# A change to a kernel

A Trainium2 kernel in raw Bass. Each change is traced through the code before it is run; then its result is given, and at the end why.

## The inputs

The reference program's inputs, by name, type and shape:

~~~text
x: float32 [100000, 128]
src: int32 [25000]
dst: int32 [25000]
edge_attr_4: float32 [25000, 4]
edge_attr_8: float32 [25000, 8]
edge_type_8: int32 [25000]
edge_weight: float32 [25000]
node_vec1: float32 [100000, 1]
node_vec1_n2: float32 [100000, 1]
L0_gnn_weight: float32 [128, 128]
L0_gnn_bias: float32 [128]
L1_gnn_W1: float32 [128, 128]
L1_gnn_b1: float32 [128]
L1_gnn_Wg: float32 [128, 128]
L1_gnn_att_src: float32 [1, 4, 32]
L1_gnn_att_dst: float32 [1, 4, 32]
L1_gnn_bias_g: float32 [128]
L1_gnn_W2: float32 [128, 128]
L1_gnn_b2: float32 [128]
L2_gnn_hyperedge_weight: float32 [20000]
L2_gnn_W: float32 [128, 128]
L2_gnn_b: float32 [128]
L3_gnn_w1_s: float32 [32, 32]
L3_gnn_w1_v: float32 [32, 32]
L3_gnn_Wfc1: float32 [8, 64]
L3_gnn_Wfc2: float32 [64, 128]
L3_gnn_w2_s: float32 [2, 32, 32]
L3_gnn_w2_v: float32 [2, 32, 32]
~~~

## The kernel

This version passes the check below. Parts that the changes do not touch are left out, as marked.

~~~python
import math
from contextlib import ExitStack
import concourse.bass as bass
from concourse import mybir
N, E, D = 100000, 25000, 128
M = 20000
H, C = 4, 32
MUL, NSC, HID = 32, 8, 64
P = 128
TILES = math.ceil(E / P)
EP = TILES * P
F = 256
LANES = EP // F
GROUP = 4
NG = TILES // GROUP
GE = GROUP * P
UNROLL = 4
ROW = 132
COL_A, COL_B, COL_HW, COL_DV = 128, 129, 130, 131
SPARE = UNROLL * GROUP * P
TABLE = N + 1 + SPARE
REC = 16
R_SRC, R_DST, R_W, R_LAST, R_A4, R_A8 = 0, 1, 2, 3, 4, 8
# ... lines 24 to 28 left out
BIG_NUM = 1.0e30
# ... lines 30 to 44 left out
        self.step, self.place = step, place
        self.g = step * UNROLL + place
        self.slot = place % 2
    def use(self, slots=2):
        return self.step * (UNROLL // slots) + self.place // slots
    def before(self, n=1):
        carry = -((self.place - n) // UNROLL)
        return Group(self.step - carry if carry else self.step, (self.place - n) % UNROLL)
    def after(self):
        return Group(self.step + 1, 0) if self.place == UNROLL - 1 else Group(self.step, self.place + 1)
    def from_(self, n):
        return not isinstance(self.g, int) or self.g >= n
def group(g):
    return Group(g // UNROLL, g % UNROLL)
# ... lines 59 to 68 left out
    def wait(self, eng, name, G):
        k = G.place % self.n
        base = self.start[name] * len(range(k, NG, self.n))
        eng.wait_ge(self.sems[k], (G.use(self.n) + 1) * self.loops[name] + base)
# ... lines 73 to 75 left out
class Order:
    def __init__(self, eng, sem):
        self.eng, self.sem, self.base, self.off = eng, sem, 0, 0
    def done(self, ins):
        self.off += 1
        ins.then_inc(self.sem, 1)
        return self.off
    def need(self, at):
        self.eng.wait_ge(self.sem, self.base + at)
    def link(self, ins):
        self.need(self.done(ins))
def for_groups(eng, body, order=None):
# ... lines 88 to 96 left out
        for place in range(UNROLL):
# ... lines 98 to 101 left out
        order.base, order.off = 0, first + (NG // UNROLL - 1) * UNROLL * steady
    assert NG % UNROLL == 1
    body(group(NG - 1))
def build_gnn(nc, x, src, dst, edge_attr_4, edge_attr_8, edge_weight, node_vec1, node_vec1_n2,
# ... lines 106 to 111 left out
    rec_d = nc.dram_tensor("rec_d", (EP, REC), fp32).ap()
    keys_dram = {k: nc.dram_tensor(f"keys_{k}", (EP + 2,), fp32).ap() for k in ("dst", "src")}
    flags_dram = {k: nc.dram_tensor(f"flags_{k}", (EP,), bf16).ap() for k in ("dst", "clip", "src")}
# ... lines 115 to 121 stand in the diff
        def sb(name, shape, dt=fp32):
# ... lines 123 to 129 stand in the diff
        rec_s = sb("rec_s", [P, TILES * 4])
        sc_s = sb("sc_s", [P, TILES * 4])
        sc_d = sb("sc_d", [P, TILES * 4])
        al = sb("al", [P, TILES * H])
        key_col = {k: sb(f"key_{k}", [P, TILES]) for k in ("dst", "src")}
        last_col = sb("last_col", [P, TILES])
        cnt_col = sb("cnt_col", [P, TILES])
        steps_down = sb("steps_down", [1, 1], i32)
        wt_col = sb("wt_col", [P, TILES])
        hsc_col = sb("hsc_col", [P, TILES])
# ... lines 140 to 144 left out
        pos = sb("pos", [P, F], i32)
        one = sb("one", [1, P])
        zero_col = sb("zero_col", [P, 1])
        exp_warm = sb("exp_warm", [P, 1])
# ... lines 149 to 163 stand in the diff
        rec_st = big[:, 0:4096]
        src_i, dst_i = big[:, 4096:4352].bitcast(i32), big[:, 4352:4608].bitcast(i32)
# ... lines 166 to 177 left out
        LB = NV + 3 * PER_LANE
        left_rows = big[0:LEFT, LB:LB + ROW]
        zeros = big[:, LB + ROW:LB + ROW + SPARE // P * ROW]
# ... lines 181 to 197 stand in the diff
        asked, answered = sem("pe_asked"), sem("pe_answered")
        pads_ready, raw_in, rec_ready, raw_stored = sem("pads_ready"), sem("raw_in"), sem("rec_ready"), sem("raw_stored")
# ... lines 200 to 204 left out
        left_in, left_sum, left_out = sem("left_in"), sem("left_sum"), sem("left_out")
        keys_ready, keys_stored, keys_in = sem("keys_ready"), sem("keys_stored"), sem("keys_in")
# ... lines 207 to 209 left out
        exp_asked, exp_done = sem("exp_asked"), sem("exp_done")
        stage = sem("stage_done")
# ... lines 212 to 217 stand in the diff
        def of_rows(name):
            return recs_in if name == "BY_DST" else rows_in
        def load_unsorted(eng):
            eng.wait_ge(flag_ready, 1)
            return eng.value_load(steps_down[0:1, 0:1], min_val=0, max_val=1)
        paced = sem("paced")
        def plain(eng):
            eng.sem_inc(paced, 1)
# ... lines 226 to 232 left out
        GAT = loop_sems("gat", "var dev taken norm h hT hTs hh kept logits")
        MAPS = loop_sems("maps", "step ranked counted signed onehot placed")
        GATSUM = loop_sems("gatsum", "h turned chained biased z delta kept")
        HYP = loop_sems("hyp", "var dev taken norm h turned chained he hes")
        HYPSUM = loop_sems("hypsum", "onehot placed turned chained delta kept at atT atTs fc fcs w ws wide")
# ... lines 238 to 240 left out
        h_stored = Slots([sem(f"h_stored{k}") for k in range(2)], [("GAT", 16)])
        h_in = Slots([sem(f"h_in{k}") for k in range(UNROLL)], [("GATSUM", 16)])
        d1_stored = Slots([sem(f"d1_stored{k}") for k in range(2)], [("GATSUM", 16)])
        s2_stored = Slots([sem(f"s2_stored{k}") for k in range(UNROLL)], [("HYPSUM", 16)])
        d1_in = Slots([sem(f"d1_in{k}") for k in range(2)], [("TP", 16)])
        hes_stored = Slots([sem(f"he_stored{k}") for k in range(2)], [("HYP", 16)])
        w_stored = Slots([sem(f"w_stored{k}") for k in range(2)], [("HYPSUM", 16)])
# ... lines 248 to 254 left out
        def ring(start, size, n=2, dt=fp32):
            out = [work[:, start + k * size:start + (k + 1) * size] for k in range(n)]
            return [o.bitcast(dt) for o in out] if dt != fp32 else out
        W8 = 2 * GROUP
        rows_r = ring(0, GROUP * ROW, UNROLL)
        hst_r = ring(8544, 512)
        in_r = ring(0, 512, UNROLL)
        small = ring(2144, 128)
        v_r = ring(2400, 512)
        h_r = ring(3424, 512)
        keys_r = ring(4448, 512, UNROLL)
        flag_r = [k.bitcast(bf16)[:, 0:512] for k in keys_r]
        uT_r = ring(7536, 512)
        diag_r = ring(8560, 512)
        dl_r = ring(9584, GROUP * ROW)
        dl4h_r = dl_r + ring(2400, GROUP * ROW)
# ... lines 271 to 276 stand in the diff
        dl, kp = work[0:LANES, 0:256], work[0:LANES, 256:512]
        jump_e, jump_o = work[0:LANES, 512:641], work[0:LANES, 644:773]
        step_e = [work[0:LANES, 6496 + k * 512:7008 + k * 512] for k in range(2)]
# ... lines 280 to 282 left out
        n_sign, n_eq, n_blk, row_f, col_f, run_f, tmp_c = (work[:, 11136 + k * TILES:11136 + (k + 1) * TILES] for k in range(7))
# ... lines 284 to 289 left out
        hT8 = ring(6496, 1024)
# ... lines 291 to 297 left out
        def wide(ap, n=128):
            return ap.unsqueeze(2).broadcast_to([ap.shape[0], ap.shape[1], n])
        def over(ap, n):
            return ap.unsqueeze(1).broadcast_to([ap.shape[0], n, ap.shape[1]])
        def cols4(tile, G, width=4):
            return tile[:, bass.ds(G.g * width, width)] if not isinstance(G.g, int) else tile[:, G.g * width:(G.g + 1) * width]
# ... lines 304 to 306 left out
        SMALL_LOADS = [
            (wts["W0"][:, :], L0_W), (wts["W1"][:, :], W1), (wts["Wg"][:, :], Wg), (wts["W2"][:, :], W2),
            (wts["L2"][:, :], L2_W),
            (wts["C"][:, :], L0_b.partition_broadcast(P)), (wts["K1"][:, :], b2.partition_broadcast(P)),
            (wts["K2"][:, :], L2_b.partition_broadcast(P)),
# ... lines 312 to 317 stand in the diff
        def dense_chunk(eng, seq, i, q):
            seq.wait_ge(dense_in[q], (i + 1) * 16)
# ... lines 320 to 323 left out
            eng.tensor_tensor(d_[:, :, 0:D], d_[:, :, 0:D], over(wts["C"][:, :], CHUNK), ALU.add).then_inc(dense_sum[q], 1)
        def runs_of(dram, G):
            part = dram[bass.ds(G.g * GE, GE), :] if not isinstance(G.g, int) else dram[G.g * GE:(G.g + 1) * GE, :]
            return part.rearrange("(p t) c -> p (t c)", t=GROUP)
        def rows_of(dram, G):
            part = dram[bass.ds(G.g * GE, GE), :] if not isinstance(G.g, int) else dram[G.g * GE:(G.g + 1) * GE, :]
            return part.rearrange("(t p) c -> p t c", p=P)
        def load_flags(eng, G, which, S):
# ... lines 332 to 334 left out
            part = k[bass.ds(G.g * GE, GE)] if not isinstance(G.g, int) else k[G.g * GE:(G.g + 1) * GE]
            eng.dma_start(flag_r[G.place], part.partition_broadcast(P)).then_inc(flags_at.of(G), 16)
        @block.sync
        def _(sp):
# ... lines 339 to 391 left out
            sp.dma_start(left_rows[:, 0:D], x[P * PER_LANE:N, :]).then_inc(left_in, 16)
            sp.dma_start(left_rows[:, COL_A:COL_A + 1], node_vec1[P * PER_LANE:N, :]).then_inc(left_in, 16)
            sp.dma_start(left_rows[:, COL_B:COL_B + 1], node_vec1_n2[P * PER_LANE:N, :]).then_inc(left_in, 16)
            sp.wait_ge(left_sum, 1)
            sp.dma_start(table[P * PER_LANE:N, :], left_rows).then_inc(left_out, 16)
# ... lines 397 to 403 stand in the diff
            stage_end(sp, 1)
            sp.wait_ge(lanes_free, 1)
            k = keys_dram["dst"]
            sp.dma_start(dl, k[1:EP + 1].rearrange("(q f) -> q f", f=F)).then_inc(lanes_in, 16)
            sp.dma_start(kp[1:LANES, :], k[F + 1 - P:EP + 1 - P].rearrange("(q f) -> q f", f=F)).then_inc(lanes_in, 16)
            for_groups(sp, lambda G: load_flags(sp, G, "src", GCN))
            def load_keys(G):
# ... lines 411 to 413 left out
                part = k[bass.ds(G.g * GE + 1, GE)] if not isinstance(G.g, int) else k[G.g * GE + 1:(G.g + 1) * GE + 1]
                sp.dma_start(keys_r[G.place][0:LANES, :], part.partition_broadcast(LANES)).then_inc(keys_at.of(G), 16)
# ... lines 416 to 418 left out
            def store(G):
                sp.wait_ge(GAT["kept"], G.g + 1)
# ... lines 421 to 428 stand in the diff
                sp.dma_start(runs_of(d1_dram, G), dl_r[G.slot][:, 0:512]).then_inc(d1_stored.of(G), 16)
            def body(G):
                load_flags(sp, G, "dst", GATSUM)
                if G.from_(UNROLL):
                    sp.wait_ge(GATSUM["h"], G.g - (UNROLL - 1))
                    plain(sp)
                sp.dma_start(in_r[G.place], at(h_dram, G, 512)).then_inc(h_in.of(G), 16)
                if G.from_(UNROLL):
                    store(G.before(UNROLL))
# ... lines 438 to 446 left out
            def body(G):
                load_flags(sp, G, "clip", HYP)
                if G.from_(3):
                    store(G.before(3))
# ... lines 451 to 462 left out
            def body(G):
                load_flags(sp, G, "src", HYPSUM)
                if G.from_(2):
                    store(G.before(2))
                    store_sums(G.before(2))
# ... lines 468 to 474 left out
            def body(G):
                load_flags(sp, G, "dst", TP)
                if G.from_(2):
                    sp.wait_ge(TP["kept"], G.g - 1)
                    plain(sp)
                sp.dma_start(d1_r[G.slot], runs_of(d1_dram, G)).then_inc(d1_in.of(G), 16)
# ... lines 481 to 483 left out
        def _(pool):
# ... lines 485 to 525 left out
            def every_group(body):
                for g in range(NG):
                    body(group(g))
# ... lines 529 to 560 left out
            def body(G):
                if G.from_(UNROLL):
                    pool.wait_ge(GAT["taken"], G.g - (UNROLL - 1))
                for of, to in ((idx["src_d"], big[:, G.g * GROUP * ROW:(G.g + 1) * GROUP * ROW]), (idx["dst_d"], rows_r[G.place])):
                    for t in range(GROUP):
                        at_ = G.g * GROUP + t
                        g_.indirect_dma_start(to[:, t * ROW:(t + 1) * ROW], None, table,
# ... lines 568 to 575 stand in the diff
            take = gathers("HYPSUM", he_dram, [idx["last_s"]], HYPSUM["turned"], D)
            add = adds("HYPSUM", idx["add_s"], HYPSUM["kept"], dl4h_r)
            def body(G):
                take(G)
                if G.from_(3):
                    add(G.before(3))
# ... lines 582 to 589 left out
            def body(G):
                take(G)
                if G.from_(late):
                    add(group(G.g - late))
# ... lines 594 to 599 left out
        def _(pe):
            T = nc.tensor
            count = [0]
            def asked_next():
                count[0] += 1
                pe.wait_ge(asked, count[0])
# ... lines 606 to 636 left out
            before = count[0]
# ... lines 638 to 644 left out
            with pe.If(unsorted < 1):
                pe.wait_ge(asked, count[0])
                pe.sem_inc(answered, count[0] - before)
# ... lines 648 to 652 left out
            T.matmul(bank[1][:, 0:8], wts["Wg"][:, :], att[:, :], start=True, stop=True).then_inc(answered, 1)
            asked_next()
            T.matmul(bank[1][:, 128:256], wts["lbgB"][:, :], wts["W2T"][:, :], start=True, stop=True)
# ... lines 656 to 662 stand in the diff
                    carries(1, bwd_row)
                    to_cols(fb)
# ... lines 665 to 690 left out
            def delta(G):
# ... lines 692 to 701 left out
            def body(G):
                turn(G)
                if G.from_(2):
                    delta(G.before(2))
# ... lines 706 to 721 left out
            def place(G):
                pe.wait_ge(MAPS["onehot"], G.g + 1)
                for t in range(GROUP):
                    last = T.matmul(bank[4][:, 0:TILES], hot_r[G.slot][:, t * P:(t + 1) * P],
                                    place_r[G.slot][:, t * TILES:(t + 1) * TILES],
                                    start=isinstance(G.g, int) and G.g == 0 and t == 0,
                                    stop=isinstance(G.g, int) and G.g == NG - 1 and t == GROUP - 1)
                last.then_inc(MAPS["placed"], 1)
            for_groups(pe, place)
            stage_end(pe, 2)
            def turn(G):
                pe.wait_ge(GAT["h"], G.g + 1)
                if G.from_(2):
                    pe.wait_ge(GAT["hTs"], G.g - 1)
# ... lines 736 to 738 left out
                last.then_inc(GAT["hT"], 1)
            def project(G):
                pe.wait_ge(GAT["hTs"], G.g + 1)
# ... lines 742 to 756 stand in the diff
                if G.from_(1):
# ... lines 758 to 764 stand in the diff
                for b in range(2):
                    c0 = (h % 2) * F + b * P
                    last = T.transpose(bank[2 + h // 2][0:LANES, c0:c0 + P], alc[:, b::2, h], ident[:, :])
            last.then_inc(answered, 1)
            carries(H, fwd_row)
# ... lines 770 to 782 stand in the diff
                turn_tiles(G, GATSUM, h_r[G.slot], bank[G.slot]).then_inc(GATSUM["turned"], 1)
            def delta(G):
                pe.wait_ge(GATSUM["z"], G.g + 1)
                if G.from_(2):
                    pe.wait_ge(GATSUM["kept"], G.g - 1)
# ... lines 788 to 790 left out
                last.then_inc(GATSUM["delta"], 1)
            def body(G):
                turn(G)
                if G.from_(2):
                    delta(G.before(2))
# ... lines 796 to 801 left out
                turn_tiles(G, HYP, h_r[G.slot], bank[G.slot]).then_inc(HYP["turned"], 1)
# ... lines 803 to 809 left out
            def body(G):
                turn(G)
                if G.from_(1):
                    back(G.before())
# ... lines 814 to 818 left out
                turn_tiles(G, HYPSUM, rows_r[G.place], bank[G.slot]).then_inc(HYPSUM["turned"], 1)
            def delta(G):
# ... lines 821 to 843 left out
            def place(G):
                pe.wait_ge(HYPSUM["onehot"], G.g + 1)
                for t in range(GROUP):
                    last = T.matmul(bank[7][:, 0:TILES], hot_s[:, t * P:(t + 1) * P], place_s[:, t * TILES:(t + 1) * TILES],
                                    start=isinstance(G.g, int) and G.g == 0 and t == 0,
                                    stop=isinstance(G.g, int) and G.g == NG - 1 and t == GROUP - 1)
                last.then_inc(HYPSUM["placed"], 1)
            def body(G):
# ... lines 852 to 861 stand in the diff
            def turn(G):
                pe.wait_ge(TP["h"], G.g + 1)
# ... lines 864 to 867 left out
                last.then_inc(TP["hT"], 1)
# ... lines 869 to 885 left out
            def delta(G):
# ... lines 887 to 894 left out
            def body(G):
                turn(G)
                linear(G)
                if G.from_(1):
                    turn_features(G.before())
                if G.from_(2):
                    delta(G.before(2))
# ... lines 902 to 907 left out
        def _(act):
# ... lines 909 to 929 left out
                def body(G):
                    of_rows(name).wait(act, name, G)
                    S_.copy(cols4(to, G, 4 * n).rearrange("p (t c) -> p t c", c=n),
                           rows_r[G.place][:, 0:4 * REC].rearrange("p (t c) -> p t c", c=REC)[:, :, 0:n]
                           ).then_inc(R["taken"], 1)
# ... lines 935 to 942 left out
                act.sem_inc(R["taken"], NG)
# ... lines 944 to 978 left out
            def norm(G, S, v, h, tiles, stat):
                act.wait_ge(S["norm"], G.g + 1)
                for t in range(tiles):
                    last = S_.activation(h[:, t * P:(t + 1) * P], v(t), ACT.Relu, bias=stat[:, 8 + t:9 + t],
                                        scale=stat[:, t:t + 1])
                last.then_inc(S["h"], 1)
            def keep(G):
                act.wait_ge(GCN["delta"], G.g + 1)
                to = cols4(big, G, GROUP * ROW).rearrange("p (t c) -> p t c", c=ROW)
                S_.copy(to[:, :, 0:D], t4(bank[4 + G.slot][:, :]))
                S_.copy(to[:, :, COL_DV], bank[6 + G.slot][:, 0:GROUP]).then_inc(GCN["kept"], 1)
# ... lines 990 to 995 left out
            def body(G):
                deviations(G, GCN, GROUP)
                if G.from_(2):
                    act.wait_ge(GCN["turned"], G.g - 1)
                weigh(G)
                norm(G, GCN, lambda t: v_r[G.slot][:, t * P:(t + 1) * P], h_r[G.slot], GROUP, small[G.slot])
                if G.from_(3):
                    keep(G.before(3))
# ... lines 1004 to 1008 left out
            S_.activation(dvis_s[:, :], dvis_s[:, :], ACT.Sqrt).then_inc(roots, 1)
            def signs(G):
# ... lines 1011 to 1014 left out
                for t in range(GROUP):
                    last = S_.activation(junk[4 + t], bank[2 * G.place + t // 2][:, t % 2 * F:t % 2 * F + P], ACT.Sign,
                                        bias=key[:, t:t + 1], scale=-1.0, accum_out=s[:, t:t + 1])
                last.then_inc(MAPS["signed"], 1)
# ... lines 1019 to 1029 stand in the diff
                    act.wait_ge(GAT["hT"], G.g - 1)
                norm(G, GAT, lambda t: v8[G.slot][:, t * P:(t + 1) * P], h8[G.slot], W8, small[G.slot])
                if G.from_(2):
                    keep(G.before(2))
                act.wait_ge(GAT["hT"], G.g + 1)
                for k in range(2):
# ... lines 1036 to 1050 stand in the diff
            stage_end(act, 4)
            def biased(G):
# ... lines 1053 to 1075 stand in the diff
                if G.from_(2):
                    hes_stored.wait(act, "HYP", G.before(2))
                s4 = cols4(hsc_col, G)
                for t in range(GROUP):
                    last = S_.mul(dl_r[G.slot][:, t * P:(t + 1) * P], bank[4 + G.slot][:, t * P:(t + 1) * P], s4[:, t:t + 1])
                last.then_inc(HYP["hes"], 1)
            def body(G):
                deviations(G, HYP, GROUP)
                if G.from_(2):
                    act.wait_ge(HYP["turned"], G.g - 1)
                norm(G, HYP, lambda t: cols4(big, G, GROUP * ROW)[:, t * ROW:t * ROW + D], h_r[G.slot], GROUP, small[G.slot])
                if G.from_(2):
                    keep(G.before(2))
# ... lines 1089 to 1092 left out
            def keep(G):
# ... lines 1094 to 1097 left out
                s4 = cols4(dvis_s, G)
# ... lines 1099 to 1142 left out
        def _(dve):
# ... lines 1144 to 1147 left out
            def ask(ins):
                count[0] += 1
                ins.then_inc(asked, 1)
                dve.wait_ge(answered, count[0])
# ... lines 1152 to 1166 left out
            def to_int(ap):
                return ap.bitcast(i32)
# ... lines 1169 to 1172 left out
            def step(bufs, b, dist, ask_pe=False):
# ... lines 1174 to 1176 left out
                ins = V.tensor_tensor(y_[:, :, 1, :], x_[:, :, 0, :], x_[:, :, 1, :], ALU.max)
# ... lines 1178 to 1234 left out
            def run_flags(k_, p_, n_, kind):
                done(V.tensor_tensor(sprev, k_, p_, ALU.is_equal))
                if kind:
                    V.tensor_tensor(same[kind], k_, p_, ALU.is_equal).then_inc(flags_ready, 1)
                done(V.tensor_tensor(snext, k_, n_, ALU.is_equal))
                done(V.tensor_scalar(eqp, k_, p_[:, 0:1], None, ALU.is_equal))
                done(V.tensor_scalar(eqn, k_, n_[:, F - 1:F], None, ALU.is_equal))
                link(V.tensor_tensor(isl, k_, n_, ALU.not_equal))
# ... lines 1243 to 1254 left out
            def head(ap, h):
                return ap[:, h * F:(h + 1) * F]
# ... lines 1257 to 1290 left out
                V.tensor_tensor(left_rows[:, 0:D], left_rows[:, 0:D], wts["C"][0:LEFT, :], ALU.add).then_inc(left_sum, 1)
# ... lines 1292 to 1309 left out
            to_cols(V.tensor_copy(fb, keyl), key_col["dst"][:, :])
            rec3 = rec[:, :].rearrange("p (t c) -> p t c", c=REC)
            def prepare_weights():
# ... lines 1313 to 1316 left out
                ask(V.tensor_copy(wts["lbgB"][:, :], lbg.broadcast_to([P, P])))
                link(V.tensor_copy(attw[:, :], bank[1][:, 0:8]))
# ... lines 1319 to 1332 stand in the diff
                link(V.tensor_scalar(wts["B1"][:, :], wts["B1"][:, :], 1.0 / math.sqrt(MUL), None, ALU.mult))
                out_scale = 1.0 / math.sqrt(2.0 * MUL) / math.sqrt(16.0)
# ... lines 1335 to 1433 left out
                done(V.tensor_tensor(t4(v_r[G.slot]), r[:, :, 0:D], over(wts["C"][:, :], GROUP), ALU.subtract))
# ... lines 1435 to 1447 left out
            def body(G):
                front(G)
                if G.from_(2):
                    chains(G.before(2))
                scales(G, GCN, GROUP)
# ... lines 1453 to 1490 left out
            def body(G):
                steps(G)
                if G.from_(1):
                    counts(G.before())
            for_groups(dve, body, order)
            counts(group(NG - 1))
            dve.wait_ge(MAPS["counted"], NG)
# ... lines 1498 to 1509 stand in the diff
                    done(V.tensor_scalar(hot[:, t * P:(t + 1) * P], iota[:, 0:P], row[:, t:t + 1], None, ALU.is_equal))
                    ins = V.tensor_scalar(place[:, t * TILES:(t + 1) * TILES], iota[:, 0:TILES], col[:, t:t + 1], of[:, t:t + 1],
# ... lines 1512 to 1516 left out
            def onehots(G):
                if G.from_(2):
                    dve.wait_ge(MAPS["placed"], G.g - 1)
                onehot(G, hot_r[G.slot], place_r[G.slot], iota_f, row_f, col_f, run_f).then_inc(MAPS["onehot"], 1)
            for_groups(dve, onehots, order)
            dve.wait_ge(MAPS["placed"], NG)
# ... lines 1523 to 1531 stand in the diff
            def body(G):
                rows_in.wait(dve, "GAT", G)
                if G.from_(2):
                    dve.wait_ge(GAT["h"], G.g - 1)
# ... lines 1536 to 1542 left out
                V.tensor_copy(cols4(sc_d, G, 16).rearrange("p (t c) -> p t c", c=4), rd[:, :, D:ROW]
                              ).then_inc(GAT["taken"], 1)
                need(order.off)
                statistics(G, GAT, lambda t: v8[G.slot][:, t * P:(t + 1) * P], W8)
                scales(G, GAT, W8)
# ... lines 1548 to 1567 stand in the diff
            carries(H, ends_of(fw, H, F - 1), fb[:, F - 1:F], ALU.max, ALU.add, -BIG_NUM, True)
            for h in range(H):
# ... lines 1570 to 1574 left out
            V.tensor_tensor(alb, alb, bw, ALU.subtract).then_inc(exp_asked, 1)
            dve.wait_ge(exp_done, 1)
# ... lines 1577 to 1624 stand in the diff
                r = cols4(big, G, GROUP * ROW).rearrange("p (t c) -> p t c", c=ROW)[:, :, 0:D]
                V.tensor_tensor(r, r, t4(in_r[G.place]), ALU.add).then_inc(HYP["taken"], 1)
                dve.wait_ge(HYP["taken"], G.g + 1)
                plain(dve)
                statistics(G, HYP, lambda t: cols4(big, G, GROUP * ROW)[:, t * ROW:t * ROW + D], GROUP)
            def scale(G):
# ... lines 1631 to 1636 left out
            def body(G):
                front(G)
                if G.from_(1):
                    chain(G.before(), HYP, "HYP", [bank[1 - G.slot]], uT_r, "he")
                scale(G)
# ... lines 1642 to 1646 left out
            def widen(G):
# ... lines 1648 to 1660 left out
                times(5, 3, w[:, :, 3:4, :], 1).then_inc(HYPSUM["wide"], 1)
            link(V.tensor_scalar(to_int(place_s[:, 0:TILES]), pos[:, 0:TILES], F - 1, None, ALU.bitwise_and))
            link(V.tensor_copy(iota_s, to_int(place_s[:, 0:TILES])))
            link(V.tensor_scalar(to_int(place_s[:, 0:TILES]), idx["e_s"][:, :], P - 1, None, ALU.bitwise_and))
            link(V.tensor_copy(row_s, to_int(place_s[:, 0:TILES])))
# ... lines 1666 to 1677 stand in the diff
            stage_end(dve, 7)
            def front(G):
                rows_in.wait(dve, "TP", G)
# ... lines 1681 to 1683 left out
                V.tensor_tensor(t4(x3_r[G.slot]), t4(in_r[G.place]), over(wts["K2"][:, :], GROUP), ALU.add
                                ).then_inc(TP["taken"], 1)
                dve.wait_ge(TP["taken"], G.g + 1)
# ... lines 1687 to 1707 left out
            def keep(G):
# ... lines 1709 to 1712 left out
                for t in range(GROUP):
                    c = slice(t * P, (t + 1) * P)
                    ins = V.scalar_tensor_tensor(to[:, t * ROW:t * ROW + D], bank[7][:, c], b4[:, 4 * t + 1:4 * t + 2],
# ... lines 1716 to 1720 left out
            def body(G):
                front(G)
                if G.from_(1):
                    features(G.before())
                if G.from_(2):
                    chain2(G.before(2))
                if G.from_(3):
                    keep(G.before(3))
# ... lines 1729 to 1758 left out
~~~

## The check

Each version is built for the chip and then run in the instruction-level simulator with its race detector on. The run must end, and the outputs must be finite and agree with the reference within bounds. A version can fail by a data race, a semaphore race, a deadlock, NaN or inf, wrong values, a read of memory that it has not written, or a refusal by the build. The simulator fills memory that was never written with NaN and refuses most reads of bytes that still belong to an earlier tile.

## Change 1, to the kernel above

~~~diff
--- before.py
+++ after.py
@@ -115,7 +115,7 @@
     he_dram = nc.dram_tensor("he", (EP, D), fp32).ap()
     w_dram = nc.dram_tensor("edge_w", (P, TILES * 2 * D), fp32).ap()
     h_dram = nc.dram_tensor("gat_h", (P, TILES * D), fp32).ap()
-    d1_dram = nc.dram_tensor("d1", (EP + 1, D), fp32).ap()
+    d1_dram = nc.dram_tensor("d1", (EP + GE, D), fp32).ap()
     s2_dram = nc.dram_tensor("s2", (EP, D), fp32).ap()
     ctx = ExitStack()
     with ctx:
@@ -123,7 +123,8 @@
             return ctx.enter_context(nc.sbuf_tensor(name, shape, dt))
         def sem(name):
             return ctx.enter_context(nc.semaphore(name))
-        bank = [ctx.enter_context(nc.psum_tensor(f"bank{k}", [P, 512], fp32)) for k in range(8)]
+        banks = ctx.enter_context(nc.psum_tensor("banks", [P, 8 * 512], fp32))
+        bank = [banks[:, k * 512:(k + 1) * 512] for k in range(8)]
         big = sb("big", [P, TILES * ROW])
         work = sb("work", [P, 14736])
         rec = sb("rec", [P, TILES * REC])
@@ -149,15 +150,15 @@
         eps_col = sb("eps_col", [P, 1])
         edge_mark = sb("edge_mark", [1, 2])
         wts = {k: sb(f"w_{k}", [P, P]) for k in
-               ("W0", "W1", "WF", "Wg", "WgT", "W2", "W2T", "L2", "L2T", "B1", "B2a", "B2b",
+               ("W0", "W1", "Wg", "WgT", "W2", "W2T", "L2", "L2T", "B1", "B2a", "B2b",
                 "C", "K1", "K2")}
         wts["K3"], wts["lbgB"] = work[:, 13712:13840], work[:, 13840:13968]
         att = sb("att", [P, 8])
         attw = sb("attw", [P, 8])
         attF = sb("attF", [P, 8])
         att_c = sb("att_c", [P, 16])
-        bF4 = work[0:1, 14224:14736]
-        cols = sb("cols", [P, 4])
+        cols = sb("cols", [P, 6])
+        WFa = sb("WFa", [P, P + H])
         fc1 = sb("fc1", [NSC, HID])
         fc2 = sb("fc2", [HID, 4 * MUL])
         wv_st = sb("wv_st", [P, 3 * 32])
@@ -181,17 +182,17 @@
         assert LB + (SPARE // P + 1) * ROW <= TILES * ROW
         hw_last = wv_st[:, 95:96]
         worst = wv_st[:, 94:95]
-        SC = 2400
-        wk = [work[0:LANES, SC + k * F:SC + (k + 1) * F] for k in range(18)]
+        SC = 9568
+        wk = [work[0:LANES, SC + k * F:SC + (k + 1) * F] for k in range(10)]
+        wk += [work[0:LANES, 2400 + k * F:2400 + (k + 1) * F] for k in range(8)]
         keyl, prevl, nextl, sprev, snext, eqp, eqn, isl = wk[0:8]
         fa, fb, posf, trash = wk[8:12]
         clipl, clprev, clnext = wk[12:15]
         same = {k: wk[15 + n].bitcast(bf16)[:, 0:F] for n, k in enumerate(("dst", "clip", "src"))}
-        SC += 18 * F
+        SC += 10 * F
         ends, endz, carry = (work[0:LANES, SC + 4 * k:SC + 4 * k + 4] for k in range(3))
         rows, run = work[0:4, SC + 16:SC + 272], work[0:4, SC + 272:SC + 372]
-        SC += 384
-        alb, fw, bw, tt4 = (work[0:LANES, SC + k * H * F:SC + (k + 1) * H * F] for k in range(4))
+        alb, fw, bw, tt4 = (work[0:LANES, k:k + H * F] for k in (6496, 7520, 3424, 2400))
         weights_in = sem("weights_in")
         consts_ready = sem("consts_ready")
         vec = sem("vec_order")
@@ -212,6 +213,8 @@
         flag_ready = sem("flag_ready")
         ids_in = sem("ids_in")
         roots = sem("roots_ready")
+        def stage_pass(eng):
+            eng.sem_inc(stage, 1)
         def stage_end(eng, n):
             eng.sem_inc(stage, 1)
             eng.wait_ge(stage, 5 * n)
@@ -271,6 +274,7 @@
         z_r = ring(10640, 512)
         t1_r = ring(11664, 512)
         row_r = ring(12688, 512)
+        t2_r = ring(12688, 512)
         wide_r = ring(6496, 1024, 1) + ring(8560, 1024, 1)
         x3_r = ring(6496, 512)
         d1_r = ring(13712, 512)
@@ -312,6 +316,9 @@
             (cols[:, 0:1], b1.unsqueeze(1)), (cols[:, 1:2], bias_g.unsqueeze(1)),
             (fc1[:, :], Wfc1), (fc2[:, :], Wfc2),
         ]
+        def projected(G):
+            return banks[:, 2048 + 1024 * G.slot:3072 + 1024 * G.slot].rearrange("p (k c) -> p k c", k=2)[:, :, 0:2 * (P + H)
+                         ].rearrange("p k (t c) -> p k t c", t=2)
         def rows_at(ap, i, q):
             at_ = (i * DBUF + q) * CHUNK
             return ap[:, at_:at_ + CHUNK] if isinstance(i, int) else ap[:, bass.ds(at_, CHUNK)]
@@ -397,7 +404,8 @@
             sp.dma_start(table[N:N + 1, :], zeros[0:1, 0:ROW]).then_inc(left_out, 16)
             sp.dma_start(table[N + 1:TABLE, :].rearrange("(p r) c -> p (r c)", p=P), zeros[:, 0:SPARE // P * ROW]
                          ).then_inc(left_out, 16)
-            sp.dma_start(d1_dram[EP:EP + 1, :], zeros[0:1, ROW:ROW + D]).then_inc(left_out, 16)
+            sp.dma_start(d1_dram[EP:EP + GE, :].rearrange("(p t) c -> p (t c)", t=GROUP), zeros[:, ROW:ROW + GROUP * D]
+                         ).then_inc(left_out, 16)
             sp.wait_ge(left_out, 64)
             for k in range(DBUF):
                 sp.wait_ge(dense_out[k], 16 * len(range(k, NCHUNK, DBUF)))
@@ -421,8 +429,10 @@
                 sp.dma_start(at(h_dram, G, 512), hst_r[G.slot]).then_inc(h_stored.of(G), 16)
             for_groups(sp, store)
             h_stored.wait_all(sp, "GAT")
-            stage_end(sp, 3)
-            stage_end(sp, 4)
+            stage_pass(sp)
+            stage_pass(sp)
+            sp.wait_ge(GAT["taken"], NG)
+            sp.wait_ge(GAT["hT"], NG)
             def store(G):
                 sp.wait_ge(GATSUM["kept"], G.g + 1)
                 plain(sp)
@@ -568,8 +578,16 @@
                                               bass.IndirectOffsetOnAxis(ap=of[:, at_:at_ + 1], axis=0)
                                               ).then_inc(rows_in.of(G), 16)
             every_group(body)
-            stage_end(pool, 3)
+            stage_pass(pool)
             stage_end(pool, 4)
+            def front(G):
+                if G.from_(2):
+                    pool.wait_ge(GATSUM["turned"], G.g - 1)
+                h_in.wait(pool, "GATSUM", G)
+                g_.tensor_tensor(h_r[G.slot].rearrange("p (a c) -> p a c", c=C),
+                                 in_r[G.place].rearrange("p (a c) -> p a c", c=C), wide(cols4(al, G, 16), C), ALU.mult
+                                 ).then_inc(GATSUM["h"], 1)
+            every_group(front)
             stage_end(pool, 5)
             every_group(gathers("HYP", d1_dram, [idx["run_d"]], HYP["taken"], D, in_r))
             stage_end(pool, 6)
@@ -656,7 +674,7 @@
             T.matmul(bank[0][:, 0:128], wts["W1"][:, :], wts["WgT"][:, :], start=True, stop=True)
             T.matmul(bank[0][:, 128:136], wts["W1"][:, :], attw[:, :], start=True, stop=True)
             T.matmul(bank[0][:, 136:144], wts["K3"][:, :], attw[:, :], start=True, stop=True)
-            T.matmul(bank[0][0:1, 256:384], cols[:, 0:1], wts["WgT"][:, :], start=True, stop=True).then_inc(answered, 1)
+            T.matmul(bank[0][:, 256:257], wts["WgT"][:, :], cols[:, 0:1], start=True, stop=True).then_inc(answered, 1)
             def runs_by_dst(k):
                 if k == RUNS_AT:
                     to_cols(fa)
@@ -742,15 +760,11 @@
                 if G.from_(2):
                     pe.wait_ge(GAT["kept"], G.g - 1)
                     pe.wait_ge(GAT["logits"], G.g - 1)
-                x_, b = hT8[G.slot], bank[4 + G.slot]
-                T.matmul(b[:, :], one[0:1, :], bF4[0:1, :], start=True, stop=False)
-                for t in range(GROUP):
-                    T.matmul(b[:, t * P:(t + 1) * P], x_[:, t * P:(t + 1) * P], wts["WF"][:, :],
-                             start=False, stop=t == GROUP - 1)
-                for t in range(GROUP):
-                    o = bank[6 + G.slot][:, t * H:(t + 1) * H]
-                    T.matmul(o, x_[:, t * P:(t + 1) * P], attF[:, 0:4], start=True, stop=False)
-                    last = T.matmul(o, x_[:, 512 + t * P:512 + (t + 1) * P], attF[:, 4:8], start=False, stop=True)
+                x_ = hT8[G.slot]
+                for t in range(GROUP):
+                    o = bank[4 + 2 * G.slot + t // 2][:, t % 2 * (P + H):(t % 2 + 1) * (P + H)]
+                    T.matmul(o, x_[:, t * P:(t + 1) * P], WFa[:, :], start=True, stop=False)
+                    last = T.matmul(o[:, P:P + H], x_[:, 512 + t * P:512 + (t + 1) * P], attF[:, 4:8], start=False, stop=True)
                 last.then_inc(GAT["hh"], 1)
             def body(G):
                 turn(G)
@@ -758,7 +772,7 @@
                     project(G.before())
             for_groups(pe, body)
             project(group(NG - 1))
-            stage_end(pe, 3)
+            stage_pass(pe)
             asked_next()
             alc = al[:, :].rearrange("p (t h) -> p t h", h=H)
             for h in range(H):
@@ -770,13 +784,12 @@
             carries(H, bwd_row)
             carries(H, fwd_row)
             carries(H, bwd_row)
-            asked_next()
             for h in range(H):
+                asked_next()
                 for b in range(2):
-                    c0 = (h % 2) * TILES + b * LANES
-                    last = T.transpose(bank[2 + h // 2][:, c0:c0 + LANES], tt4[:, h * F + b * P:h * F + (b + 1) * P],
+                    last = T.transpose(bank[2 + h][:, b * LANES:(b + 1) * LANES], tt4[:, h * F + b * P:h * F + (b + 1) * P],
                                        ident[0:LANES, 0:LANES])
-            last.then_inc(answered, 1)
+                last.then_inc(answered, 1)
             stage_end(pe, 4)
             def turn(G):
                 pe.wait_ge(GATSUM["h"], G.g + 1)
@@ -852,10 +865,10 @@
                 net_in(G)
                 turn(G)
                 net_mid(G)
+                place(G)
                 if G.from_(1):
                     delta(G.before())
                 net_out(G)
-                place(G)
             for_groups(pe, body)
             delta(group(NG - 1))
             stage_end(pe, 7)
@@ -1019,11 +1032,15 @@
             for_groups(act, signs)
             act.wait_ge(MAPS["signed"], NG)
             stage_end(act, 2)
+            act.dma_start(keyl, keys_dram["dst"][1:EP + 1].rearrange("(q f) -> q f", f=F)).then_inc(keys_in, 16)
+            act.dma_start(prevl, keys_dram["dst"][0:EP].rearrange("(q f) -> q f", f=F)).then_inc(keys_in, 16)
+            act.dma_start(nextl, keys_dram["dst"][2:EP + 2].rearrange("(q f) -> q f", f=F)).then_inc(keys_in, 16)
             def keep(G):
                 act.wait_ge(GAT["hh"], G.g + 1)
                 if G.from_(2):
                     h_stored.wait(act, "GAT", G.before(2))
-                S_.copy(hst_r[G.slot], bank[4 + G.slot][:, :]).then_inc(GAT["kept"], 1)
+                S_.copy(hst_r[G.slot].rearrange("p (k t c) -> p k t c", k=2, c=P), projected(G)[:, :, :, 0:P]
+                        ).then_inc(GAT["kept"], 1)
             def body(G):
                 deviations(G, GAT, W8)
                 if G.from_(2):
@@ -1036,15 +1053,13 @@
                     last = S_.copy(hT8[G.slot][:, k * 512:(k + 1) * 512], bank[2 * G.slot + k][:, :])
                 last.then_inc(GAT["hTs"], 1)
             for_groups(act, body)
+            act.wait_ge(roots, 3)
+            S_.activation(wt_col[:, :], wt_col[:, :], ACT.Sqrt).then_inc(roots, 1)
+            S_.activation(exp_warm[:, :], zero_col[:, :], ACT.Exp)
             keep(group(NG - 2))
             keep(group(NG - 1))
             act.wait_ge(GAT["kept"], NG)
-            stage_end(act, 3)
-            act.dma_start(keyl, keys_dram["dst"][1:EP + 1].rearrange("(q f) -> q f", f=F)).then_inc(keys_in, 16)
-            act.dma_start(prevl, keys_dram["dst"][0:EP].rearrange("(q f) -> q f", f=F)).then_inc(keys_in, 16)
-            act.dma_start(nextl, keys_dram["dst"][2:EP + 2].rearrange("(q f) -> q f", f=F)).then_inc(keys_in, 16)
-            act.wait_ge(keys_in, 32 * 2 + 48)
-            S_.activation(exp_warm[:, :], zero_col[:, :], ACT.Exp)
+            stage_pass(act)
             act.wait_ge(exp_asked, 1)
             S_.activation(alb, alb, ACT.Exp).then_inc(exp_done, 1)
             act.wait_ge(exp_done, 1)
@@ -1053,23 +1068,22 @@
                 act.wait_ge(GATSUM["chained"], G.g + 1)
                 if G.from_(2):
                     act.wait_ge(GATSUM["z"], G.g - 1)
-                S_.activation(t1_r[G.slot], uT_r[G.slot], ACT.Identity, bias=cols[:, 1:2]).then_inc(GATSUM["biased"], 1)
+                S_.activation(t1_r[G.slot], uT_r[G.slot], ACT.Identity, bias=cols[:, 4:5])
+                S_.activation(t2_r[G.slot], uT_r[G.slot], ACT.Identity, bias=cols[:, 5:6], scale=0.01
+                              ).then_inc(GATSUM["biased"], 1)
             def keep(G):
                 act.wait_ge(GATSUM["delta"], G.g + 1)
                 if G.from_(2):
                     d1_stored.wait(act, "GATSUM", G.before(2))
                 S_.copy(dl_r[G.slot][:, 0:512], bank[4 + G.slot][:, :]).then_inc(GATSUM["kept"], 1)
             def body(G):
-                if G.from_(1):
-                    biased(G.before())
-                if G.from_(2):
-                    keep(G.before(2))
+                biased(G)
+                if G.from_(3):
+                    keep(G.before(3))
             for_groups(act, body)
-            biased(group(NG - 1))
+            keep(group(NG - 3))
             keep(group(NG - 2))
             keep(group(NG - 1))
-            act.wait_ge(roots, 3)
-            S_.activation(wt_col[:, :], wt_col[:, :], ACT.Sqrt).then_inc(roots, 1)
             stage_end(act, 5)
             def keep(G):
                 act.wait_ge(HYP["he"], G.g + 1)
@@ -1319,14 +1333,15 @@
                 for b, w in enumerate(("WgT", "W2T", "L2T")):
                     link(V.tensor_copy(wts[w][:, :], bank[0][:, b * P:(b + 1) * P]))
                 ask(V.tensor_copy(att_c[:, 0:1], lbg))
-                link(V.tensor_copy(wts["WF"][:, :], bank[0][:, 0:P]))
+                link(V.tensor_copy(WFa[:, :], bank[0][:, 0:P + H]))
                 link(V.tensor_copy(attF[:, :], bank[0][:, 128:136]))
                 link(V.tensor_copy(att_c[:, 8:16], bank[0][:, 136:144]))
                 link(V.tensor_tensor(att_c[:, 0:4], att_c[:, 8:12], att_c[:, 12:16], ALU.add))
                 for k in range(1, 4):
                     link(V.tensor_copy(att_c[:, 4 * k:4 * k + 4], att_c[:, 0:4]))
-                for k in range(GROUP):
-                    link(V.tensor_copy(bF4[:, k * P:(k + 1) * P], bank[0][0:1, 256:384]))
+                link(V.tensor_tensor(cols[:, 3:4], cols[:, 1:2], bank[0][:, 256:257], ALU.add))
+                link(V.tensor_tensor(cols[:, 4:5], cols[:, 3:4], cols[:, 2:3], ALU.subtract))
+                link(V.scalar_tensor_tensor(cols[:, 5:6], cols[:, 3:4], 0.01, cols[:, 2:3], ALU.mult, ALU.subtract))
                 link(V.tensor_tensor(wts["K1"][:, :], wts["K1"][:, :], bank[1][:, 128:256], ALU.add))
                 link(V.tensor_tensor(wts["K1"][:, :], wts["K1"][:, :], wts["K2"][:, :], ALU.add))
                 V.tensor_tensor(wts["C"][:, :], wts["C"][:, :], wts["K1"][:, :], ALU.add).then_inc(biases_ready, 1)
@@ -1498,12 +1513,18 @@
             need(order.off)
             dve.wait_ge(MAPS["signed"], NG)
             link(V.tensor_tensor(n_sign, n_sign, n_eq, ALU.add))
-            link(V.tensor_scalar(n_sign, n_sign, 0.5, float(P // 2 - P - 1 - EP), ALU.mult, ALU.add))
+            link(V.tensor_scalar(n_sign, n_sign, 0.5, float(P // 2 - P - 1), ALU.mult, ALU.add))
             link(V.scalar_tensor_tensor(run_f, n_blk, float(P), n_sign, ALU.mult, ALU.add))
             link(V.tensor_tensor(n_eq, n_eq, n_blk, ALU.min))
             link(V.tensor_scalar(n_eq, n_eq, 1.0, None, ALU.min))
+            part, lane = to_int(n_sign), to_int(tmp_c)
+            done(V.tensor_scalar(part, pos[:, 0:TILES], 8, None, ALU.logical_shift_right))
+            link(V.tensor_scalar(lane, pos[:, 0:TILES], GROUP - 1, 7, ALU.bitwise_and, ALU.logical_shift_left))
+            link(V.tensor_tensor(part, part, lane, ALU.bitwise_or))
+            link(V.tensor_scalar(n_blk, part, float(EP), None, ALU.add))
+            link(V.tensor_tensor(run_f, run_f, n_blk, ALU.subtract))
             link(V.tensor_tensor(run_f, run_f, n_eq, ALU.mult))
-            link(V.tensor_scalar(run_f, run_f, float(EP), None, ALU.add))
+            link(V.tensor_tensor(run_f, run_f, n_blk, ALU.add))
             def onehot(G, hot, place, iota, row_c, col_c, of_c):
                 row, col, of = (cols4(c, G) for c in (row_c, col_c, of_c))
                 for t in range(GROUP):
@@ -1523,9 +1544,16 @@
             link(V.tensor_copy(idx["run_d"][:, :], bank[4][:, 0:TILES]))
             to_runs(idx["run_d"][:, :], [to_int(n_sign), to_int(n_eq)])
             stage_end(dve, 2)
+            dve.wait_ge(keys_in, 64 + 48)
+            run_flags(keyl, prevl, nextl, None)
+            need(order.off)
+            link(V.tensor_scalar(fa, sprev, 1.0, BIG_NUM, ALU.subtract, ALU.mult))
+            link(V.tensor_scalar(fb, eqp, 1.0, BIG_NUM, ALU.subtract, ALU.mult))
             def logits(G):
                 dve.wait_ge(GAT["hh"], G.g + 1)
-                done(V.tensor_tensor(small[G.slot][:, 112:128], bank[6 + G.slot][:, 0:16], att_c[:, :], ALU.add))
+                done(V.tensor_tensor(small[G.slot][:, 112:128].rearrange("p (k t h) -> p k t h", k=2, t=2),
+                                     projected(G)[:, :, :, P:P + H],
+                                     att_c[:, :].rearrange("p (k t h) -> p k t h", k=2, t=2), ALU.add))
                 need(order.off)
                 V.scalar_tensor_tensor(cols4(al, G, 16), small[G.slot][:, 112:128], 0.2, small[G.slot][:, 112:128],
                                        ALU.mult, ALU.max).then_inc(GAT["logits"], 1)
@@ -1548,20 +1576,28 @@
                 if G.from_(2):
                     logits(G.before(2))
             for_groups(dve, body, order)
+            s4 = sc_s[:, :].rearrange("p (t c) -> p t c", c=4)
+            d4 = sc_d[:, :].rearrange("p (t c) -> p t c", c=4)
+            dve.wait_ge(GAT["taken"], NG)
+            V.tensor_scalar(wt_col[:, :], s4[:, :, 3], 1.0, None, ALU.max).then_inc(roots, 1)
+            done(V.tensor_tensor(rec3[:, :, R_A4:R_A4 + 4], rec3[:, :, R_A4:R_A4 + 4], wide(s4[:, :, 0], 4), ALU.mult))
+            dve.wait_ge(roots, 4)
+            link(V.reciprocal(wt_col[:, :], wt_col[:, :]))
+            link(V.tensor_scalar(hsc_col[:, :], key_col["dst"][:, :], float(M), None, ALU.is_lt))
+            link(V.tensor_tensor(wt_col[:, :], wt_col[:, :], hsc_col[:, :], ALU.mult))
+            link(V.tensor_scalar(hsc_col[:, :], cnt_col[:, :], 1.0, None, ALU.max))
+            link(V.reciprocal(hsc_col[:, :], hsc_col[:, :]))
+            link(V.tensor_tensor(hsc_col[:, :], hsc_col[:, :], d4[:, :, 2], ALU.mult))
             logits(group(NG - 2))
             logits(group(NG - 1))
             dve.wait_ge(GAT["logits"], NG)
-            s4 = sc_s[:, :].rearrange("p (t c) -> p t c", c=4)
-            d4 = sc_d[:, :].rearrange("p (t c) -> p t c", c=4)
-            stage_end(dve, 3)
-            dve.wait_ge(keys_in, 64 + 48)
-            run_flags(keyl, prevl, nextl, None)
-            ask(V.tensor_copy(fb, keyl))
+            stage_pass(dve)
+            count[0] += 1
+            dve.sem_inc(asked, 1)
+            dve.wait_ge(answered, count[0])
             for k in range(2):
                 done(V.tensor_copy(alb[:, 512 * k:512 * (k + 1)], bank[2 + k][0:LANES, :]))
             need(order.off)
-            link(V.tensor_scalar(fa, sprev, 1.0, BIG_NUM, ALU.subtract, ALU.mult))
-            link(V.tensor_scalar(fb, eqp, 1.0, BIG_NUM, ALU.subtract, ALU.mult))
             for h in range(H):
                 done(V.tensor_tensor_scan(head(fw, h), fa, head(alb, h), -BIG_NUM, ALU.add, ALU.max))
             need(order.off)
@@ -1577,48 +1613,31 @@
             run_sums(alb, fw, H)
             link(V.scalar_tensor_tensor(h4(fw), h4(fw), 1e-16, over(isl, H), ALU.add, ALU.mult))
             spread_last(fw, bw, H)
-            link(V.reciprocal(bw, bw))
-            ask(V.tensor_tensor(tt4, alb, bw, ALU.mult))
             alc = al[:, :].rearrange("p (q b h) -> p h b q", b=2, h=H)
+            def turned_back(h):
+                dve.wait_ge(answered, count[0] - (H - 1) + h if h == H - 1 else count[0] - 1)
+                done(V.tensor_copy(alc[:, h], bank[2 + h][:, 0:TILES].rearrange("p (b q) -> p b q", b=2)))
             for h in range(H):
-                c0 = (h % 2) * TILES
-                link(V.tensor_copy(alc[:, h], bank[2 + h // 2][:, c0:c0 + TILES].rearrange("p (b q) -> p b q", b=2)))
+                link(V.reciprocal(head(bw, h), head(bw, h)))
+                V.tensor_tensor(head(tt4, h), head(alb, h), head(bw, h), ALU.mult).then_inc(asked, 1)
+                count[0] += 1
+                if h:
+                    turned_back(h - 1)
+            turned_back(H - 1)
+            need(order.off)
             stage_end(dve, 4)
-            def front(G):
-                if G.from_(2):
-                    dve.wait_ge(GATSUM["turned"], G.g - 1)
-                h_in.wait(dve, "GATSUM", G)
-                c = cols4(al, G, 16)
-                V.tensor_tensor(h_r[G.slot].rearrange("p (a c) -> p a c", c=C),
-                                in_r[G.place].rearrange("p (a c) -> p a c", c=C), wide(c, C), ALU.mult
-                                ).then_inc(GATSUM["h"], 1)
             def leaky(G):
                 dve.wait_ge(GATSUM["biased"], G.g + 1)
                 if G.from_(2):
                     dve.wait_ge(GATSUM["delta"], G.g - 1)
-                done(V.scalar_tensor_tensor(z_r[G.slot], t1_r[G.slot], 0.01, t1_r[G.slot], ALU.mult, ALU.max))
-                need(order.off)
-                V.tensor_scalar(z_r[G.slot], z_r[G.slot], cols[:, 2:3], None, ALU.subtract).then_inc(GATSUM["z"], 1)
-            def body(G):
-                front(G)
+                V.tensor_tensor(z_r[G.slot], t1_r[G.slot], t2_r[G.slot], ALU.max).then_inc(GATSUM["z"], 1)
+            def body(G):
+                chain(G, GATSUM, "GATSUM", [bank[G.slot]], uT_r, "biased")
                 if G.from_(2):
                     leaky(G.before(2))
-                if G.from_(1):
-                    chain(G.before(), GATSUM, "GATSUM", [bank[1 - G.slot]], uT_r, "biased")
             for_groups(dve, body, order)
             leaky(group(NG - 2))
-            chain(group(NG - 1), GATSUM, "GATSUM", [bank[0]], uT_r, "biased")
             leaky(group(NG - 1))
-            dve.wait_ge(GATSUM["z"], NG)
-            V.tensor_scalar(wt_col[:, :], s4[:, :, 3], 1.0, None, ALU.max).then_inc(roots, 1)
-            dve.wait_ge(roots, 4)
-            link(V.reciprocal(wt_col[:, :], wt_col[:, :]))
-            link(V.tensor_scalar(hsc_col[:, :], key_col["dst"][:, :], float(M), None, ALU.is_lt))
-            link(V.tensor_tensor(wt_col[:, :], wt_col[:, :], hsc_col[:, :], ALU.mult))
-            link(V.tensor_scalar(hsc_col[:, :], cnt_col[:, :], 1.0, None, ALU.max))
-            link(V.reciprocal(hsc_col[:, :], hsc_col[:, :]))
-            link(V.tensor_tensor(hsc_col[:, :], hsc_col[:, :], d4[:, :, 2], ALU.mult))
-            link(V.tensor_tensor(rec3[:, :, R_A4:R_A4 + 4], rec3[:, :, R_A4:R_A4 + 4], wide(s4[:, :, 0], 4), ALU.mult))
             stage_end(dve, 5)
             def front(G):
                 rows_in.wait(dve, "HYP", G)
@@ -1666,12 +1685,14 @@
             link(V.tensor_scalar(to_int(place_s[:, 0:TILES]), idx["e_s"][:, :], 7, None, ALU.logical_shift_right))
             link(V.tensor_copy(col_s, to_int(place_s[:, 0:TILES])))
             def body(G):
-                chain(G, HYPSUM, "HYPSUM", [bank[G.slot]], uT_r, "delta")
-                widen(G)
                 if G.from_(1):
                     dve.wait_ge(HYPSUM["placed"], G.g)
                 onehot(G, hot_s, place_s, iota_s, row_s, col_s, last_col).then_inc(HYPSUM["onehot"], 1)
+                chain(G, HYPSUM, "HYPSUM", [bank[G.slot]], uT_r, "delta")
+                if G.from_(1):
+                    widen(G.before())
             for_groups(dve, body, order)
+            widen(group(NG - 1))
             dve.wait_ge(HYPSUM["placed"], NG)
             link(V.tensor_copy(idx["sum_s"][:, :], bank[7][:, 0:TILES]))
             link(V.memset(big[:, :].rearrange("p (t c) -> p t c", c=ROW)[:, :, D:ROW], 0.0))
~~~

### Trace

1. The diff, in order.
   - `d1_dram` grows to EP+512 rows.
   - `banks` becomes one PSUM tensor, with `bank[k]` as 512-column views.
   - `WF` and `bF4` go. `WFa` [P,132] and two more `cols` columns come.
   - `wk`, `alb`, `fw`, `bw`, `tt4` move inside `work`.
   - `stage_pass` (increment without wait), `t2_r` and `projected` are added.
   - The zero store to `d1` widens.
   - SP replaces barriers 3 and 4 by waits on `GAT["taken"]` and `GAT["hT"]`.
   - Pool takes over the GATSUM multiply.
   - PE: bias matmul to a column, new `project`, per-head transposes, `place` before `delta`.
   - ACT: early key loads, new `keep`, earlier Sqrt, two biased activations, keep lag 3.
   - DVE: `run_f` spare rows, early flags, weights moved into GAT, pipelined turn-back, shorter leaky, HYPSUM reorder.

2. Constants: TILES=196, EP=25088, LANES=98, NG=49, GE=512. `zeros` holds 16*132=2112 columns; the new store reads 132..643, inside it. `left_out` still gets four increments of 16, so the wait for 64 agrees.

3. Spare rows. `part = pos>>8`, or-ed with `(pos&3)<<7`, is below 512 if `pos` is p*256+f, which the later `pos & (F-1)` use supports. `n_blk` becomes EP+part, at most 25599. `(run_f - n_blk)*n_eq + n_blk` selects the run or the spare row. `part` overwrites `n_sign` after `run_f` took it, with links between. Every spare row is zeroed, and a permutation within 512-row groups keeps them in range.

4. Is the projection bias lost? Previously bF was added to every h. Now `cols[3] = bias_g + bF`, applied after the alpha-weighted sum. Alphas of one run sum to one per head, because they are divided by the run's sum, so the constant passes through. t1 = u + c3 - c2 and t2 = 0.01u + 0.01c3 - c2; their max is leaky(u+c3) - c2, as before. The new matmul gives WgT.T @ b1, the transpose of the old row.

5. `project`: for t=0,1 offsets 0 and 132, for t=2,3 the next bank; slot 0 uses banks 4,5 and slot 1 banks 6,7. The Trainium skill says a starting matmul clears written bits over the whole bank, in the quadrants its output touches, keeping data. Tile t=1 starts only after t=0's attention matmul added to columns 128:132, so no open sum is broken. `WFa[:,128:132]` equals `attF[:,0:4]`. `projected` spans 1024 columns, takes 264 of each 512, and yields [P,2,2,132], in t order.

6. ACT `keep(G)` and DVE `logits(G)` both wait on `hh >= G+1` and both read banks 4+2s and 5+2s, on different columns. Before, DVE read bank 6+slot and ACT bank 4+slot. Does this collide? The Trainium skill on PSUM says a ScalarE read beside a VectorE read of one bank and quadrant raises an error on hardware. No line orders these two reads. They are reads only, so no data order is violated. Whether the check reports read against read is not visible. In MAPS, `signs` on ACT reads `bank[2 * G.place + t // 2]`, which covers all eight banks, and DVE's `counts` has its own semaphore; its lines are left out. That suggests shared reads in the passing version without proving them. This stays the open risk.

7. Work layout. `wk[0:10]` is 9568..12128, ends and run reach 12500; `wk[10:18]` is 2400..4448. `alb` 6496..7520, `fw` to 8544, `bw` 3424..4448, `tt4` 2400..3424. GAT has `hT8` 6496..8544 and `hst_r` 8544..9568, so early key loads at 9568 miss both. MAPS columns at 11136 are finished before barrier 2, after which ACT issues the loads. DVE writes `alb` over `hT8` after `logits` NG, which follows every `hh`; PE's reads are over. `bw` and `tt4` overlap `posf`, `trash` and the clip rows, finished by that stage as far as printed; the helpers are left out.

8. Barriers. SP gives four increments early but its fifth needs GATSUM `kept`, which needs ACT past barrier 4. No engine can supply a surplus to 20. SP's early loads: `in_r` 0..2048 over `rows_r`, covered by `taken >= 49`; `flag_r` 4448..6496 is protected from h readers by `hT >= 49`. `h_dram` is covered by SP's own `wait_all`.

9. GAT tail. ACT waits `roots >= 3` after body(48), having done keep(46). DVE increments after its loop with logits(46) done. project(48) needs kept and logits at 47: both are there. Then Sqrt, DVE sees 4, ACT goes on to keep(47). No cycle.

10. First transposes: DVE increments `asked` by the sequencer after `GAT["logits"] >= NG`, so `al` is written. PE writes banks 2,3, whose hT readers precede `hh`. Later banks 4,5 are written after `exp_done`, and ACT waited `kept` 49 before exp. The banks of `carries` before exp are left out.

11. Turn-back with count c: the waits are c+1, c+2, c+3 for heads 0..2, then c+4. PE answers once per head, each head in its own bank, so a PE write and DVE read never share one.

12. GATSUM: Pool reads `in_r` and `al` in SBUF, legal for it, after barrier 4, and waits `turned >= G-1` before reusing `h_r`. For a middle G: biased(G) needs leaky(G-2), which follows chain(G) on DVE and needs delta(G-4); delta(G-4) needs keep(G-6), done at ACT trip G-3. keep(G-3) needs store(G-5), at SP trip G-1. The tail keeps 46..48 follow body(48), whose keep is 45. `t2_r` 12688..13712 misses `t1_r` and `K3`.

13. HYPSUM: onehot(G) waits placed(G-1), done in the previous PE trip; chain(G) waits turn(G), ahead of place. widen(G-1) comes next, and store(G-2) needs only widen(G-2). Waits inside `net_in` are left out, so a dependence on `wide` cannot be excluded.

14. Weighing: arithmetic, slots, counts and barriers close on the printed lines. The riskiest new access is the unordered pair of reads in step 6; for data it closes through `hh`, with `kept` and `logits` both awaited by PE before rewriting. The forecast is a pass, with a bank conflict as the main alternative.

Verdict before the run: it passes the check (chance of passing: 62 in 100).

### Result

The version failed with a data race.

~~~text
PsumBankConflict: PSUM bank conflict (core 0): Activation READ(banks) and the earlier DVE READ(banks) both use PSUM bank 4, partitions 0-31, and nothing orders them: the earlier instruction is DVE instruction #2250 and engine Activation is only synchronized with DVE instructions through #2249.
Prior Instruction I-14720 : DVE TensorTensor wait:S[gat_hh]>=1 out=[dt.float32@work_set+2256:[[14736, 128], [1, 16]]] in=[dt.float32@banks_set+2176:[[4096, 128], [512, 2], [132, 2], [1, 4]], dt.float32@att_c_set:[[16, 128], [1, 16]]] op=AluOpType.add  update:S[vec_order]++1
Current Instruction I-10873 : ACT TensorCopy wait:S[gat_hh]>=1 out=[dt.float32@work_set+8544:[[14736, 128], [1, 512]]] in=[dt.float32@banks_set+2048:[[4096, 128], [512, 2], [132, 2], [1, 128]]]  update:S[gat_kept]++1
~~~

## Trying a fix

Step 6 found this: on bank 4, ACT instruction I-10873, `keep`, and DVE #2250, `logits`, share only `gat_hh`>=1. A repair can order the two reads; making `logits` await `kept` also puts the last ACT reads before DVE's next request to PE.

~~~diff
--- before.py
+++ after.py
@@ -1552,4 +1552,5 @@
             def logits(G):
                 dve.wait_ge(GAT["hh"], G.g + 1)
+                dve.wait_ge(GAT["kept"], G.g + 1)
                 done(V.tensor_tensor(small[G.slot][:, 112:128].rearrange("p (k t h) -> p k t h", k=2, t=2),
                                      projected(G)[:, :, :, P:P + H],
~~~

Each `logits(G)` now follows `keep(G)`, and PE's next write already awaits both. In trip G, DVE finishes `scales(G)` before waiting for `keep(G-2)`, so ACT's `norm(G)` can proceed. At the tail, DVE's `roots` increment precedes its waits for groups 47 and 48. No cycle shows. A fault hidden later, above all in the left-out carries or HYPSUM lines, is the larger risk. Chance of passing: 72 in 100.

The patched version passed the check.

The pass confirms that ordering `logits` after `keep` removes the reported conflict and that no deadlock follows; the patched version was not run on a chip. It cures the fault. It gives up the overlap of the two reads of one group, and `logits` now also stands behind `keep`'s wait for the store of two groups earlier. Ordering `keep` after `logits` would order the same pair, but it would not put ACT's last reads before DVE's next request to PE, and the banks that `carries` writes are in left-out lines. The kept `hh` wait in `logits` is now redundant.

## Why change 1 failed

The Trainium skill's PSUM page gives the rule: two engines on one bank and quadrant at once collide, even in disjoint columns and with ScalarE and VectorE both reading. Before the change ACT read `bank[4 + G.slot]` and DVE `bank[6 + G.slot]`, so separate banks protected them. On a chip overlapping reads raise error 1004, and the colliding readers mostly get wrong data.

The trace in hindsight. Step 6 reached the pair, the banks and the missing order, then left it as an open risk: "They are reads only, so no data order is violated. Whether the check reports read against read is not visible." The first sentence is the wrong test. The page it cited lists reads against reads as collisions that return wrong data, so the pair was a fault on the chip whatever the check reported. That the check reports it is known from the result.

Step 6 also took the MAPS `signs` reads as a hint that the passing kernel shares banks. No printed line shows DVE reading the same bank at the same time there, so the inference had no support. The step had noted the separate banks of the earlier reads, but did not conclude that the change had removed the separation that kept them safe.

Step 14 repeats the error. It closes the pair through `hh`, which releases both readers together, and through PE's waits on `kept` and `logits`, which protect only the next write.

To carry over. When a change puts data that two engines read or write into one PSUM bank and the same 32-partition quadrant, check that semaphores order the two accesses against each other. A shared wait on the producer is not enough, and disjoint columns or read-only access do not excuse it.
